# A change to a kernel

A Trainium2 kernel in Tile for eight cores. Each change is traced through the code before it is run; then its result is given, and at the end why.

## The inputs

From the reference program:

~~~python
kernel_name = 'mk_seq_preln_d2_jaxref_r4_dcb6ec'
~~~

The reference program's inputs, by name, type and shape, before any split over the cores:

~~~text
L0_attn_x: bfloat16 [16, 512, 256]
L0_attn_Wqkv: bfloat16 [256, 768]
L0_attn_Wout: bfloat16 [256, 256]
L0_ffn_Wr: bfloat16 [8, 256]
L0_ffn_br: bfloat16 [8]
L0_ffn_Wl1: bfloat16 [8, 256, 1024]
L0_ffn_bl1: bfloat16 [8, 1024]
L0_ffn_Wl2: bfloat16 [8, 512, 256]
L0_ffn_bl2: bfloat16 [8, 256]
L0_ffn_biases_N: bfloat16 [8]
L1_attn_Wq: bfloat16 [256, 256]
L1_attn_bq: bfloat16 [256]
L1_attn_Wk: bfloat16 [256, 256]
L1_attn_bk: bfloat16 [256]
L1_attn_Wv: bfloat16 [256, 256]
L1_attn_bv: bfloat16 [256]
L1_attn_Wo: bfloat16 [256, 256]
L1_attn_bo: bfloat16 [256]
L1_ffn_weight: bfloat16 [256, 256]
~~~

## The kernel

This version passes the check below.

~~~python
import numpy as np
import ml_dtypes
from concourse import mybir
BF = mybir.dt.bfloat16
F32 = mybir.dt.float32
AF = mybir.ActivationFunctionType
ALU = mybir.AluOpType
AX = mybir.AxisListType
T = 512
NT = 4
D = 256
H = 16
E = 8
LIM = 60.0
LAG = 2
def input_shard_spec():
    return {"L0_attn_x": (("core_a", "core_b", "hbm"), None, None)}
def _tables():
    t = np.arange(T, dtype=np.float64)
    half = 8
    theta = 1.0 / 10000.0 ** (np.arange(half) / half)
    fr = np.concatenate([theta, theta])[:, None] * t[None, :]
    cs0 = np.concatenate([np.cos(fr), np.sin(fr)], 0)
    inv = 1.0 / 10000.0 ** (np.arange(0, 16, 2) / 16)
    fr1 = np.repeat(inv, 2)[:, None] * t[None, :]
    base = (np.arange(0, 16, 2) + 0.4 * 16) / (1.4 * 16)
    power = (t - T // 2) / 512.0
    sc = base[:, None] ** power[None, :]
    sc = np.concatenate([sc, sc], 0)
    csq = np.concatenate([np.cos(fr1) * sc, np.sin(fr1) * sc], 0)
    csk = np.concatenate([np.cos(fr1) / sc, np.sin(fr1) / sc], 0)
    f = np.concatenate([np.tile(a, (4, 1)) for a in (cs0, csq, csk)] + [np.tile(np.arange(8.0), (128, 1))], 1).astype(np.float32)
    ident = np.eye(128)
    k = np.arange(128)[:, None]
    q = np.arange(128)[None, :]
    m1 = (q >= k) * 1.0
    m2 = (k > q) * 1.0
    i16 = np.eye(16)
    dup = np.kron(np.eye(4), np.block([[i16, i16], [i16, i16]]))
    ind = np.kron(np.eye(4), np.ones((32, 1)))
    ind8 = np.kron(np.eye(8), np.ones((16, 1)))
    b = np.concatenate([ident, m1, m2, m1, dup, ind, ind8], 1).astype(ml_dtypes.bfloat16)
    return f, b
def kernel(tc, ins, outs):
    nc = tc.nc
    ftab, btab = _tables()
    ftab_d = nc.inline_tensor(ftab, name="ftab")
    btab_d = nc.inline_tensor(btab, name="btab")
    x_d = ins["L0_attn_x"]
    PE, DVE, ACT, POOL, SP = nc.tensor, nc.vector, nc.scalar, nc.gpsimd, nc.sync
    from contextlib import ExitStack
    with ExitStack() as st:
        cp = st.enter_context(tc.sbuf_pool(name="const", bufs=1))
        wk = st.enter_context(tc.sbuf_pool(name="work", bufs=2))
        ps_mm = st.enter_context(tc.psum_pool(name="psmm", bufs=8))
        def mmt(shape, dt=F32):
            return ps_mm.tile(shape, dt, name="mm", tag="mm")
        def rows(name, ap):
            return ap.rearrange("(k p) n -> p k n", p=128)
        xin = [cp.tile([128, NT, D], BF, name=f"xin{s}") for s in range(2)]
        bt = cp.tile([128, 652], BF, name="bt")
        wqkv = cp.tile([128, 2, 768], BF, name="wqkv")
        ft = cp.tile([128, 3, T], F32, name="ft")
        iota8 = cp.tile([128, E], F32, name="iota8")
        wout = cp.tile([128, 2, D], BF, name="wout")
        w1 = [cp.tile([128, 2, 1024], BF, name=f"w1_{e}") for e in range(E)]
        w2 = [cp.tile([128, 4, D], BF, name=f"w2_{e}") for e in range(E)]
        wl_n = cp.tile([128, 4, 2, D], BF, name="wl_n")
        wf_n = cp.tile([128, 2, D], BF, name="wf_n")
        wr_n = cp.tile([E, D], BF, name="wr_n")
        brow = cp.tile([1, 16], BF, name="brow")
        bl1_n = cp.tile([64, 128], BF, name="bl1_n")
        bl2 = cp.tile([E, D], BF, name="bl2")
        bqk_r = cp.tile([8, 4, 32], BF, name="bqk_r")
        bkT = cp.tile([128, 2], BF, name="bkT")
        bo_r = cp.tile([1, D], BF, name="bo_r")
        bk_n = cp.tile([2, 128], BF, name="bk_n")
        xv = x_d.rearrange("s (t p) d -> s p t d", p=128)
        SP.dma_start(out=xin[0][:], in_=xv[0])
        SP.dma_start(out=wqkv[:], in_=ins["L0_attn_Wqkv"].rearrange("(k p) n -> p k n", p=128))
        SP.dma_start(out=bt[:], in_=btab_d[:, :])
        SP.dma_start(out=ft[:, 0], in_=ftab_d[:, 0:T])
        SP.dma_start(out=xin[1][:], in_=xv[1])
        SP.dma_start(out=wout[:], in_=ins["L0_attn_Wout"].rearrange("(k p) n -> p k n", p=128))
        SP.dma_start(out=iota8[:], in_=ftab_d[:, 3 * T : 3 * T + E])
        SP.dma_start(out=wr_n[:], in_=ins["L0_ffn_Wr"][:, :])
        SP.dma_start(out=bl1_n[:], in_=ins["L0_ffn_bl1"].rearrange("e (c p) -> (e c) p", p=128))
        SP.dma_start(out=brow[:, 0:8], in_=ins["L0_ffn_br"][None, :])
        SP.dma_start(out=brow[:, 8:16], in_=ins["L0_ffn_biases_N"][None, :])
        SP.dma_start(out=bl2[:], in_=ins["L0_ffn_bl2"][:, :])
        for e in range(2):
            SP.dma_start(out=w1[e][:], in_=ins["L0_ffn_Wl1"][e].rearrange("(k p) n -> p k n", p=128))
            SP.dma_start(out=w2[e][:], in_=ins["L0_ffn_Wl2"][e].rearrange("(k p) n -> p k n", p=128))
        for i, n in enumerate(("Wq", "Wv", "Wk", "Wo")):
            SP.dma_start(out=wl_n[:, i], in_=ins["L1_attn_" + n].rearrange("(k p) n -> p k n", p=128))
        SP.dma_start(out=bqk_r[0:4, :, 0:16], in_=ins["L1_attn_bq"].rearrange("(c h j) -> c h j", c=4, h=4))
        SP.dma_start(out=bqk_r[4:8, :, 0:16], in_=ins["L1_attn_bv"].rearrange("(c h j) -> c h j", c=4, h=4))
        SP.dma_start(out=bk_n[:], in_=ins["L1_attn_bk"].rearrange("(a p) -> a p", p=128))
        SP.dma_start(out=bo_r[:], in_=ins["L1_attn_bo"][None, :])
        SP.dma_start(out=wf_n[:], in_=ins["L1_ffn_weight"].rearrange("(k p) n -> p k n", p=128))
        SP.dma_start(out=ft[:, 1:3], in_=ftab_d[:, T : 3 * T].rearrange("p (a t) -> p a t", a=2))
        for e in range(2, E):
            SP.dma_start(out=w1[e][:], in_=ins["L0_ffn_Wl1"][e].rearrange("(k p) n -> p k n", p=128))
            SP.dma_start(out=w2[e][:], in_=ins["L0_ffn_Wl2"][e].rearrange("(k p) n -> p k n", p=128))
        ident, M12, M121, dup, ind = bt[:, 0:128], bt[:, 128:384], bt[:, 128:512], bt[:, 512:640], bt[:, 640:644]
        ind8 = bt[:, 644:652]
        M1, M2121 = bt[:, 128:256], bt[:, 256:512]
        ones16 = cp.tile([H, 1], F32, name="ones16")
        DVE.memset(ones16[:], 1.0)
        ok0 = cp.tile([8, 2], F32, name="ok0")
        ok = cp.tile([H, 2], F32, name="ok")
        flag = cp.tile([1, 1], mybir.dt.int32, name="flag")
        ones_r = cp.tile([1, 128], BF, name="ones_r")
        DVE.memset(ones_r[:], 1.0)
        nhalf = cp.tile([128, NT], F32, name="nhalf")
        DVE.memset(nhalf[:], -0.5)
        etile = cp.tile([128, NT], F32, name="etile")
        DVE.memset(etile[:], float(np.exp(1.0)))
        filler = cp.tile([128, T], BF, name="filler")
        DVE.memset(filler[:], 0.0)
        keep_warm = [True]
        def warm(out):
            if keep_warm[0]:
                PE.matmul(out, lhsT=filler[:, 0:128], rhs=filler[:, 0 : out.shape[1]], start=True, stop=True)
        def spin(n):
            p = mmt([128, T])
            for _ in range(n):
                warm(p[:, 0:376])
        spin(13)
        def transp_half(src, xT, tp):
            pt = mmt([128, 2, 256], BF)
            for i in range(2):
                for k in range(2):
                    PE.transpose(pt[:, k, i * 128 : (i + 1) * 128], src[:, i, k * 128 : (k + 1) * 128], ident)
            DVE.tensor_copy(xT[:, :, tp * 256 : (tp + 1) * 256], pt[:])
        class Norm:
            def __init__(self, xs):
                self.xs = xs
                self.mv = wk.tile([128, NT, 2], F32, name="mv", bufs=5)
                self.rstd = wk.tile([128, NT], F32, name="rstd", bufs=5)
                self.xT = wk.tile([128, 2, T], BF, name="xT", bufs=3)
                self.xn = {}
            def moments(self, tp):
                st6 = wk.tile([128, 2, 6], F32, name="st6", bufs=4)
                for i in range(2):
                    DVE.bn_stats(st6[:, i], self.xs[:, tp * 2 + i])
                for i in range(2):
                    DVE.bn_aggr(self.mv[:, tp * 2 + i], st6[:, i])
                r = self.rstd[:, tp * 2 : tp * 2 + 2]
                DVE.tensor_scalar_add(r, self.mv[:, tp * 2 : tp * 2 + 2, 1], 1e-5)
                POOL.tensor_tensor(r, r, nhalf[:, 0:2], ALU.pow)
            def scale(self, tp):
                self.xn[tp] = o = wk.tile([128, 2, D], BF, name="xn", bufs=5)
                for i in range(2):
                    t = tp * 2 + i
                    DVE.tensor_scalar(o[:, i], self.xs[:, t], self.mv[:, t, 0:1], self.rstd[:, t : t + 1], ALU.subtract, ALU.mult)
            def transposed(self, tp):
                transp_half(self.xn[tp], self.xT, tp)
            def steps(self, tp):
                self.moments(tp)
                yield "mom"
                self.scale(tp)
                yield "ln"
                self.transposed(tp)
                yield "xT"
        def attn(s, layer, xs, xo, mask_eng, exact=False):
            if layer == 0:
                wqk, wv, wo, bias, scale, local = wqk0f, wqkv[:, :, 512:768], wout, None, 0.25, True
                tabq = tabk = ft[:, 0]
            else:
                wqk, wv, wo, bias, scale, local = wqk1f, wvo1[:, 0], wvo1[:, 1], bqkT, 1.0 / 16.0, False
                tabq, tabk = ft[:, 1], ft[:, 2]
            ln = va = q32 = kd = on = nmax = oT = mT = None
            guard = layer == 1 and not exact
            def pre(tp):
                nonlocal ln, va, q32, kd, on, nmax, oT
                if tp == 0:
                    ln = Norm(xs)
                yield from ln.steps(tp)
                if tp == 0:
                    va = wk.tile([128, NT, H, 17], BF, name="va")
                    q32 = wk.tile([128, 4, T], BF, name="q32")
                    kd = wk.tile([128, 4, T], BF, name="kd")
                    on = wk.tile([128, NT, D], BF, name="on")
                    oT = wk.tile([128, 2, T], BF, name="oT")
                    if guard:
                        nmax = wk.tile([128, 2, H], BF, name="nmax")
                    POOL.memset(va[:, :, :, 16:17], 1.0)
                proj(0, tp)
                yield "p0"
                dupk(0, tp)
                yield "d0"
                vproj(tp)
                yield "v"
                proj(1, tp)
                yield "p1"
                dupk(1, tp)
                if exact:
                    for c in (2, 3):
                        proj(c, tp)
                        dupk(c, tp)
                yield "d1"
            def half(tp):
                return slice(tp * 256, tp * 256 + 256)
            sqs = {}
            kts = {}
            def squares(c):
                sqs[c] = sq = wk.tile([128, 2, T], BF, name="sq", tag="sq", bufs=2)
                for w, src in ((0, q32), (1, kd)):
                    POOL.tensor_tensor(sq[:, w], src[:, c], src[:, c], ALU.mult)
            def norms(c):
                sq = sqs.pop(c)
                p = mmt([128, 2, 4, NT])
                for w in range(2):
                    for t in range(NT):
                        PE.matmul(p[:, w, :, t], lhsT=sq[:, w, t * 128 : (t + 1) * 128], rhs=ind, start=True, stop=True)
                DVE.tensor_reduce(nmax[:, :, c * 4 : c * 4 + 4], p[:], axis=AX.X, op=ALU.max)
            def verdict():
                p = mmt([H, 2, 128], BF)
                for w in range(2):
                    PE.transpose(p[:, w], nmax[:, w], ident)
                m2 = wk.tile([H, 2], F32, name="m2")
                DVE.tensor_reduce(m2[:], p[:], axis=AX.X, op=ALU.max)
                DVE.tensor_tensor(m2[:, 0:1], m2[:, 0:1], m2[:, 1:2], ALU.mult)
                DVE.tensor_scalar(ok[:, s : s + 1], m2[:, 0:1], (LIM / scale) ** 2, None, ALU.is_le)
            def rowmax():
                rm = wk.tile([128, NT, H], F32, name="rm", bufs=1)
                for h in range(H):
                    b, c = 32 * (h % 4), h // 4
                    for t in range(NT):
                        k0 = max(0, t - 1) * 128 if local else 0
                        n = (t + 1) * 128 - k0
                        p = mmt([128, T])
                        PE.matmul(p[:, 0:n], lhsT=q32[b : b + 32, c, t * 128 : (t + 1) * 128], rhs=kd[b : b + 32, c, k0 : k0 + n], start=True, stop=True, tile_position=(b, 0))
                        sc = wk.tile([128, T], F32, name="sc", tag="xf", bufs=1)
                        DVE.tensor_copy(sc[:, 0:n], p[:, 0:n])
                        POOL.affine_select(out=sc[:, n - 128 : n], in_=sc[:, n - 128 : n], pattern=[[-1, 128]], compare_op=ALU.is_ge, fill=-3.0e38, base=0, channel_multiplier=1)
                        if local and n > 128:
                            POOL.affine_select(out=sc[:, 0:128], in_=sc[:, 0:128], pattern=[[1, 128]], compare_op=ALU.is_ge, fill=-3.0e38, base=-1, channel_multiplier=-1)
                        DVE.tensor_reduce(rm[:, t, h : h + 1], sc[:, 0:n], axis=AX.X, op=ALU.max)
                DVE.tensor_scalar_mul(rm[:], rm[:], -1.0)
                hi = wk.tile([128, NT, 4, 32], BF, name="rmh", tag="sq", bufs=2)
                mT = wk.tile([128, 2, T], BF, name="rmT", bufs=1)
                DVE.memset(hi[:], 0.0)
                rm4 = rm[:][:, :, None, :].to_broadcast([128, NT, 4, H])
                for w in range(2):
                    DVE.tensor_copy(hi[:, :, :, 0:H], rm4)
                    p = mmt([128, T], BF)
                    for t in range(NT):
                        PE.transpose(p[:, t * 128 : (t + 1) * 128], hi[:, t].rearrange("p g h -> p (g h)"), ident)
                    DVE.tensor_copy(mT[:, w], p[:])
                    DVE.tensor_tensor(rm[:], rm[:], hi[:, :, 0, 0:H], ALU.subtract)
                return mT
            def proj(c, tp):
                kts[c, tp] = wk.tile([128, 256], BF, name="kt", bufs=6)
                for dst, tab, w in ((kts[c, tp][:], tabk, 1), (q32[:, c, half(tp)], tabq, 0)):
                    p = mmt([128, 256])
                    for k in range(2):
                        PE.matmul(p[:], lhsT=wqk[:, k, w, c * 128 : (c + 1) * 128], rhs=ln.xT[:, k, half(tp)], start=(k == 0), stop=(k == 1))
                    if bias is None:
                        DVE.tensor_tensor(dst, p[:], tab[:, half(tp)], ALU.mult)
                    else:
                        DVE.scalar_tensor_tensor(dst, p[:], bias[:, w * 4 + c : w * 4 + c + 1], tab[:, half(tp)], ALU.add, ALU.mult)
            def dupk(c, tp):
                p = mmt([128, 256])
                PE.matmul(p[:], lhsT=dup, rhs=kts.pop((c, tp))[:], start=True, stop=True)
                ACT.activation(kd[:, c, half(tp)], p[:], AF.Copy)
            def vproj(tp):
                p = mmt([128, 2, D])
                for i in range(2):
                    t = tp * 2 + i
                    for k in range(2):
                        PE.matmul(p[:, i], lhsT=ln.xT[:, k, t * 128 : (t + 1) * 128], rhs=wv[:, k], start=(k == 0), stop=(k == 1))
                ACT.activation(va[:, tp * 2 : tp * 2 + 2, :, 0:16], p[:].rearrange("p i (h j) -> p i h j", j=16), AF.Copy)
            if local:
                groups = [[[(0, 0, 256, 0), (1, 128, 256, 256)]], [[(1, 256, 384, 0), (2, 256, 512, 128), (3, 384, 512, 384)]]]
            else:
                groups = [[[(0, 0, 256, 0), (1, 128, 256, 256)]], [[(0, 256, 512, 0), (1, 256, 512, 256)], [(2, 256, 512, 0), (3, 384, 512, 256)]]]
            steps = [(hf, c, hp, gi) for hf in range(2) for c in range(4) for hp in range(2) for gi in range(len(groups[hf]))]
            scq = {}
            ocs = {}
            ptiles = {}
            def keep_causal(v, n):
                POOL.affine_select(out=v, in_=v, pattern=[[0, 2], [0, n], [1, 128]] if n > 1 else [[0, 2], [1, 128]], compare_op=ALU.is_ge, fill=0.0, base=0, channel_multiplier=-1)
            def keep_window(v, n):
                POOL.affine_select(out=v, in_=v, pattern=[[0, 2], [0, n], [-1, 128]] if n > 1 else [[0, 2], [-1, 128]], compare_op=ALU.is_ge, fill=0.0, base=-1, channel_multiplier=1)
            def scores(i):
                hf, c, hp, gi = steps[i]
                scs = [mmt([128, T]) for r in range(2)]
                for kb, q0, q1, col in groups[hf][gi]:
                    for r in range(2):
                        b = 32 * (hp * 2 + r)
                        o = scs[r][:, col : col + q1 - q0]
                        PE.matmul(o, lhsT=kd[b : b + 32, c, kb * 128 : (kb + 1) * 128], rhs=q32[b : b + 32, c, q0:q1], start=True, stop=not exact, tile_position=(b, 0))
                        if exact:
                            h = c * 4 + hp * 2 + r
                            sel = ident[b : b + 32, b + h : b + h + 1].to_broadcast([32, 128])
                            for w in range(2):
                                PE.matmul(o, lhsT=sel, rhs=mT[b : b + 32, w, q0:q1], start=False, stop=w == 1, tile_position=(b, 0))
                scq[i] = scs
            def probs(i):
                hf, c, hp, gi = steps[i]
                g = groups[hf][gi]
                ncol = g[-1][3] + g[-1][2] - g[-1][1]
                scs = scq.pop(i)
                pt = wk.tile([128, 2, T], BF, name="pt", tag="pt", bufs=9)
                for r in range(2):
                    ACT.activation(pt[:, r, 0:ncol], scs[r][:, 0:ncol], AF.Exp, scale=scale)
                eng = DVE if (mask_eng == "both" and hp == 0 and (c % 2 == 0 or not local)) or (i >= len(steps) - 2 and not exact) else POOL
                v = pt[:].rearrange("p r (n m) -> p r n m", m=128)
                if local and eng is DVE:
                    m = (M121, M2121)[hf]
                    for r in range(2):
                        DVE.tensor_tensor(pt[:, r, 0:256], pt[:, r, 0:256], m[:, 0:256], ALU.mult)
                        DVE.tensor_tensor(pt[:, r, 256:ncol], pt[:, r, 256:ncol], m[:, 0 : ncol - 256], ALU.mult)
                elif local and hf == 0:
                    keep_causal(v[:, :, 0:3:2], 2)
                    keep_window(v[:, :, 1], 1)
                elif local:
                    keep_window(v[:, :, 0:3:2], 2)
                    keep_causal(v[:, :, 1:4:2], 2)
                elif ncol == 384 and eng is DVE:
                    for r in range(2):
                        w = v[:, r, 0:3:2]
                        DVE.tensor_tensor(w, w, M1[:, None, :].to_broadcast([128, 2, 128]), ALU.mult)
                elif ncol == 384:
                    keep_causal(v[:, :, 0:3:2], 2)
                for r in range(2):
                    for kb, q0, q1, col in g:
                        for qb in range(q0 // 128, q1 // 128):
                            ptiles[hf, c, hp, r, kb, qb] = (pt[:, r], col + qb * 128 - q0)
            def values(i):
                hf, c, hp, gi = steps[i]
                if (hf, c) not in ocs:
                    ocs[hf, c] = mmt([128, T])
                warm(ocs[hf, c][:, 136:T])
                oc = ocs[hf, c][:, 0:136].rearrange("p (q h j) -> p q h j", q=2, h=4)
                for r in range(2):
                    hl = hp * 2 + r
                    for q in range(2):
                        qb = hf * 2 + q
                        kbs = [kb for kb in range(NT) if (hf, c, hp, r, kb, qb) in ptiles]
                        for j, kb in enumerate(kbs):
                            ptt, col = ptiles[hf, c, hp, r, kb, qb]
                            PE.matmul(oc[:, q, hl], lhsT=ptt[:, col : col + 128], rhs=va[:, kb, c * 4 + hl], start=(j == 0), stop=(j == len(kbs) - 1))
                if hp == 1:
                    rec = wk.tile([128, 2, 4], F32, name="rec")
                    DVE.reciprocal(rec[:], oc[:, :, :, 16])
                    DVE.tensor_tensor(
                        on[:, hf * 2 : hf * 2 + 2, c * 64 : (c + 1) * 64].rearrange("p t (h j) -> p t h j", j=16),
                        oc[:, :, :, 0:16],
                        rec[:][:, :, :, None].to_broadcast([128, 2, 4, 16]),
                        ALU.mult,
                    )
            def output(tp):
                p = mmt([128, 2, D])
                for i in range(2):
                    t = tp * 2 + i
                    for k in range(2):
                        PE.matmul(p[:, i], lhsT=oT[:, k, t * 128 : (t + 1) * 128], rhs=wo[:, k], start=(k == 0), stop=(k == 1))
                DVE.tensor_tensor(xo[:, tp * 2 : tp * 2 + 2], p[:], xs[:, tp * 2 : tp * 2 + 2], ALU.add)
            def main():
                nonlocal mT
                if exact:
                    mT = rowmax()
                scores(0)
                yield "sc0"
                pend = []
                for i, (hf, c, hp, gi) in enumerate(steps):
                    if i + 1 < len(steps):
                        scores(i + 1)
                    if not exact and i in (0, 2, 8, 10):
                        proj(2 + i % 8 // 2, i // 8)
                    probs(i)
                    if not exact and i in (1, 3, 9, 11):
                        dupk(2 + i % 8 // 2, i // 8)
                    if bias is not None and i in (1, 2, 9, 10):
                        t = (i - 1) % 8 + i // 8 * 2
                        POOL.tensor_tensor(xs[:, t], xs[:, t], boe[:], ALU.add)
                    if guard and i in (8, 11, 14, 17):
                        squares((i - 8) // 3)
                    if guard and i in (11, 14, 17, 20):
                        norms((i - 11) // 3)
                    if guard and i == 21:
                        verdict()
                    while pend and pend[0] + LAG <= i:
                        values(pend.pop(0))
                    if gi == len(groups[hf]) - 1:
                        pend.append(i)
                    if i == 10:
                        transp_half(on[:, 0:2], oT, 0)
                    if i == 11:
                        output(0)
                    yield "exp"
                while pend:
                    values(pend.pop(0))
                    yield "val"
                transp_half(on[:, 2:4], oT, 1)
                yield "oT"
                output(1)
                yield "out"
            return pre(0), pre(1), main()
        def router(xT, xloT, tp):
            shp = [128, 2, E]
            p = mmt(shp)
            for i in range(2):
                n = 0
                for src, o in ((xT, tp * 256), (xloT, 0)):
                    for k in range(2):
                        PE.matmul(p[:, i], lhsT=src[:, k, o + i * 128 : o + (i + 1) * 128], rhs=wrT[:, k], start=(n == 0), stop=(n == 3))
                        n += 1
            l = wk.tile(shp, F32, name="lg")
            lb = wk.tile(shp, F32, name="lb")
            DVE.tensor_tensor(l[:], p[:], brb[:, None, 0:8].to_broadcast(shp), ALU.add)
            DVE.tensor_tensor(lb[:], l[:], brb[:, None, 8:16].to_broadcast(shp), ALU.add)
            m8 = wk.tile([128, 2, 8], F32, name="m8")
            i8 = wk.tile([128, 2, 8], mybir.dt.uint32, name="i8")
            for t in range(2):
                DVE.max(m8[:, t], lb[:, t])
            for t in range(2):
                DVE.max_index(i8[:, t], m8[:, t], lb[:, t])
            yield
            fi = wk.tile([128, 2, 2], F32, name="fi")
            DVE.tensor_copy(fi[:], i8[:, :, 0:2])
            o1 = wk.tile(shp, F32, name="o1")
            o2 = wk.tile(shp, F32, name="o2")
            io = iota8[:, None, :].to_broadcast(shp)
            DVE.tensor_tensor(o1[:], io, fi[:, :, 0:1].to_broadcast(shp), ALU.is_equal)
            DVE.tensor_tensor(o2[:], io, fi[:, :, 1:2].to_broadcast(shp), ALU.is_equal)
            POOL.tensor_tensor(lb[:], o2[:], o1[:], ALU.subtract)
            POOL.tensor_tensor(l[:], l[:], lb[:], ALU.mult)
            yield
            w = wk.tile([128, 2], F32, name="lm")
            DVE.reduce_sum(w[:], l[:], axis=AX.X)
            POOL.tensor_tensor(w[:], etile[:, 0:2], w[:], ALU.pow)
            POOL.tensor_scalar_add(w[:], w[:], 1.0)
            yield
            DVE.reciprocal(w[:], w[:])
            ew = wk.tile(shp, F32, name="ew")
            POOL.tensor_tensor(lb[:], lb[:], w[:][:, :, None].to_broadcast(shp), ALU.mult)
            POOL.tensor_tensor(ew[:], o2[:], lb[:], ALU.subtract)
            ewb = wk.tile(shp, BF, name="ewb")
            POOL.tensor_copy(ewb[:], ew[:])
            yield ew
            pT = mmt([E, 256], BF)
            for t in range(2):
                PE.transpose(pT[:, t * 128 : (t + 1) * 128], ewb[:, t], ident)
            ewT = wk.tile([E, 256], BF, name="ewT")
            DVE.tensor_copy(ewT[:], pT[:])
            yield ewT
        def moe(s, xs):
            ln = None
            def pre(tp):
                nonlocal ln
                if tp == 0:
                    ln = Norm(xs)
                yield from ln.steps(tp)
            def main():
                for tp in range(2):
                    hi = ln.xn[tp]
                    rt = None
                    for g in range(2):
                        hs = []
                        for e in range(4 * g, 4 * g + 4):
                            h = wk.tile([128, 4, 256], BF, name="h", bufs=6)
                            hs.append(h)
                            for c in range(4):
                                ab = mmt([128, 2, 256])
                                for i in range(2):
                                    for k in range(2):
                                        PE.matmul(ab[:, i], lhsT=w1[e][:, k, i * 512 + c * 128 : i * 512 + (c + 1) * 128], rhs=ln.xT[:, k, tp * 256 : tp * 256 + 256], start=(k == 0), stop=(k == 1))
                                sl = wk.tile([128, 256], BF, name="sl", bufs=4)
                                ACT.activation(sl[:], ab[:, 0], AF.Silu, bias=bl1T[:, e, c : c + 1])
                                DVE.scalar_tensor_tensor(h[:, c], ab[:, 1], bl1T[:, e, 4 + c : 5 + c], sl[:], ALU.add, ALU.mult)
                                n = e * 4 + c
                                if n == 0:
                                    xf = wk.tile([128, 2, D], F32, name="xf", bufs=1)
                                    lo = wk.tile([128, 2, D], BF, name="xlo", bufs=1)
                                    nb = wk.tile([128, 2], F32, name="nb")
                                    DVE.scalar_tensor_tensor(nb[:], ln.mv[:, tp * 2 : tp * 2 + 2, 0], -1.0, ln.rstd[:, tp * 2 : tp * 2 + 2], ALU.mult, ALU.mult)
                                if n in (1, 3):
                                    i = n // 2
                                    t = tp * 2 + i
                                    ACT.activation(xf[:, i], xs[:, t], AF.Identity, bias=nb[:, i : i + 1], scale=ln.rstd[:, t : t + 1])
                                    POOL.tensor_tensor(lo[:, i], xf[:, i], hi[:, i], ALU.subtract)
                                if n == 6:
                                    xloT = wk.tile([128, 2, 256], BF, name="xloT", bufs=1)
                                    transp_half(lo, xloT, 0)
                                if n == 8:
                                    rt = router(ln.xT, xloT, tp)
                                    next(rt)
                                if n in (9, 11):
                                    next(rt)
                                if n == 14:
                                    ew = next(rt)
                                if n == 20:
                                    ewT = next(rt)
                                yield "w1"
                        if g == 1:
                            p = mmt([128, 2, D])
                            for i in range(2):
                                PE.matmul(p[:, i], lhsT=ewT[:, i * 128 : (i + 1) * 128], rhs=bl2[:], start=True, stop=True)
                            DVE.tensor_tensor(xs[:, tp * 2 : tp * 2 + 2], p[:], xs[:, tp * 2 : tp * 2 + 2], ALU.add)
                        for e in range(4 * g, 4 * g + 4):
                            h = hs[e % 4]
                            p = mmt([128, 2, D])
                            for i in range(2):
                                for c in range(4):
                                    PE.matmul(p[:, i], lhsT=h[:, c, i * 128 : (i + 1) * 128], rhs=w2[e][:, c], start=(c == 0), stop=(c == 3))
                            for i in range(2):
                                t = tp * 2 + i
                                DVE.scalar_tensor_tensor(xs[:, t], p[:, i], ew[:, i, e : e + 1], xs[:, t], ALU.mult, ALU.add)
                            yield "w2"
            return pre(0), pre(1), main()
        wqk0 = cp.tile([128, 2, 2, H, 32], BF, name="wqk0")
        for k in range(2):
            src = wqkv[:, k, 0:512].rearrange("p (w h j) -> p w h j", w=2, j=16)
            ACT.activation(wqk0[:, k, :, :, 0:16], src, AF.Copy)
            ACT.activation(wqk0[:, k, :, :, 16:24], src[:, :, :, 8:16], AF.Copy, scale=-1.0)
            ACT.activation(wqk0[:, k, :, :, 24:32], src[:, :, :, 0:8], AF.Copy)
        wqk0f = wqk0[:].rearrange("p k w h j -> p k w (h j)")
        xa = [cp.tile([128, NT, D], F32, name=f"xa{s}") for s in range(2)]
        wrT = cp.tile([128, 2, E], BF, name="wrT")
        brb = cp.tile([128, 16], F32, name="brb")
        bl1T = cp.tile([128, E, 8], F32, name="bl1T")
        def prep_moe():
            p = mmt([128, 2, E], BF)
            for k in range(2):
                PE.transpose(p[:, k], wr_n[:, k * 128 : (k + 1) * 128], ident[0:E, 0:E])
            DVE.tensor_copy(wrT[:], p[:])
            p = mmt([128, 16])
            PE.matmul(p[:], lhsT=ones_r[:], rhs=brow[:], start=True, stop=True)
            DVE.tensor_copy(brb[:], p[:])
            p = mmt([128, 64], BF)
            PE.transpose(p[:], bl1_n[:], ident[0:64, 0:64])
            DVE.tensor_copy(bl1T[:].rearrange("p e c -> p (e c)"), p[:])
        def bound0():
            p = mmt([128, 2, 2, 128])
            for w in range(2):
                for c in range(2):
                    for k in range(2):
                        a = wqkv[:, k, w * 256 + c * 128 : w * 256 + c * 128 + 128]
                        PE.matmul(p[:, w, c], lhsT=a, rhs=a, start=(k == 0), stop=(k == 1))
            g = wk.tile([128, 2, 2, 128], BF, name="g", tag="sq", bufs=2)
            ACT.activation(g[:], p[:], AF.Square)
            p = mmt([8, 2, 2, 128])
            PE.matmul(p[:].rearrange("h w c n -> h (w c n)"), lhsT=ind8, rhs=g[:].rearrange("p w c n -> p (w c n)"), start=True, stop=True)
            gs = wk.tile([8, 4, 8, 16], F32, name="gs", bufs=1)
            mask = ident[0:8, 0:8]
            DVE.tensor_tensor(gs[:], p[:].rearrange("h w c (n j) -> h (w c) n j", j=16), mask[:, None, :, None].to_broadcast([8, 4, 8, 16]), ALU.mult)
            f4 = wk.tile([8, 2, 2], F32, name="f4", bufs=1)
            DVE.tensor_reduce(f4[:].rearrange("h w c -> h (w c)"), gs[:].rearrange("h a n j -> h a (n j)"), axis=AX.X, op=ALU.add)
            DVE.tensor_tensor(f4[:, 0], f4[:, 0], f4[:, 1], ALU.mult)
            DVE.tensor_scalar(ok0[:], f4[:, 0], (LIM / 64.0) ** 4, None, ALU.is_le)
        wqk1 = cp.tile([128, 2, 2, H, 32], BF, name="wqk1")
        wvo1 = cp.tile([128, 2, 2, D], BF, name="wvo1")
        wqk1f = wqk1[:].rearrange("p k w h j -> p k w (h j)")
        bqkT = cp.tile([128, 8], F32, name="bqkT")
        boe = cp.tile([128, D], F32, name="boe")
        scf = cp.tile([128, 3], F32, name="scf")
        wfT = cp.tile([128, 2, D], BF, name="wfT")
        def prep_l1():
            for i in range(4):
                for k in range(2):
                    p = mmt([128, D], BF)
                    for o in range(2):
                        PE.transpose(p[:, o * 128 : (o + 1) * 128], wl_n[:, i, o, k * 128 : (k + 1) * 128], ident)
                    if i < 2:
                        ACT.activation(wqk1[:, k, i, :, 0:16], p[:].rearrange("p (h j) -> p h j", j=16), AF.Copy)
                        src = p[:].rearrange("p (h j two) -> p h j two", h=H, two=2)
                        dst = wqk1[:, k, i, :, 16:32].rearrange("p h (j two) -> p h j two", two=2)
                        ACT.activation(dst[:, :, :, 0], src[:, :, :, 1], AF.Copy, scale=-1.0)
                        ACT.activation(dst[:, :, :, 1], src[:, :, :, 0], AF.Copy)
                    else:
                        ACT.activation(wvo1[:, i - 2, k], p[:], AF.Copy)
                    yield
            bsrc = bqk_r[:, :, 0:16].rearrange("p h (j two) -> p h j two", two=2)
            bdst = bqk_r[:, :, 16:32].rearrange("p h (j two) -> p h j two", two=2)
            DVE.tensor_scalar_mul(bdst[:, :, :, 0], bsrc[:, :, :, 1], -1.0)
            DVE.tensor_copy(bdst[:, :, :, 1], bsrc[:, :, :, 0])
            yield
            p = mmt([128, 8], BF)
            PE.transpose(p[:], bqk_r[:].rearrange("p h j -> p (h j)"), ident[0:8, 0:8])
            DVE.tensor_copy(bqkT[:], p[:])
            p = mmt([128, 2], BF)
            PE.transpose(p[:], bk_n[:], ident[0:2, 0:2])
            DVE.tensor_copy(bkT[:], p[:])
            yield
            p = mmt([128, D])
            for k in range(2):
                PE.matmul(p[:], lhsT=bkT[:, k : k + 1].to_broadcast([128, 128]), rhs=wvo1[:, 1, k], start=(k == 0), stop=False)
            PE.matmul(p[:], lhsT=ones_r[:], rhs=bo_r[:], start=False, stop=True)
            DVE.tensor_copy(boe[:], p[:])
            yield
        def prep_ffn():
            wab = cp.tile([128, 1], F32, name="wab")
            DVE.tensor_reduce(wab[:], wf_n[:].rearrange("p k n -> p (k n)"), axis=AX.X, op=ALU.add, apply_absolute_value=True)
            onesf = cp.tile([128, 128], F32, name="onesf")
            POOL.memset(onesf[:], 1.0)
            yield
            p = mmt([128, 1])
            PE.matmul(p[:], lhsT=onesf[:], rhs=wab[:], start=True, stop=True)
            DVE.tensor_scalar(scf[:, 0:1], p[:], 1.0 / 65536.0, 1e-5, ALU.mult, ALU.max)
            DVE.tensor_scalar_mul(scf[:, 1:2], scf[:, 0:1], 0.5)
            DVE.tensor_scalar_mul(scf[:, 2:3], scf[:, 0:1], -0.5)
            yield
            t1 = cp.tile([128, 2, D], BF, name="t1")
            t2 = cp.tile([128, 2, D], BF, name="t2")
            DVE.tensor_scalar(t1[:], wf_n[:], scf[:, 1:2], None, ALU.is_gt)
            DVE.tensor_scalar(t2[:], wf_n[:], scf[:, 2:3], None, ALU.is_lt)
            DVE.tensor_tensor(t1[:], t1[:], t2[:], ALU.subtract)
            yield
            for k in range(2):
                p = mmt([128, D], BF)
                for o in range(2):
                    PE.transpose(p[:, o * 128 : (o + 1) * 128], t1[:, o, k * 128 : (k + 1) * 128], ident)
                ACT.activation(wfT[:, k], p[:], AF.Copy)
            yield
        mine = [cp.tile([128, NT * D], BF, name="mine0")] + [cp.tile([128, 2 * D + 16 * h], BF, name=f"mine1{h}") for h in range(2)]
        POOL.memset(mine[2][:, 2 * D :], 0.0)
        def ffn(s, xs):
            ln = Norm(xs)
            for tp in range(2):
                yield from ln.steps(tp)
                xT = ln.xT
                p = mmt([128, 2, D])
                for i in range(2):
                    t = tp * 2 + i
                    for k in range(2):
                        PE.matmul(p[:, i], lhsT=xT[:, k, t * 128 : (t + 1) * 128], rhs=wfT[:, k], start=(k == 0), stop=(k == 1))
                dst = mine[0][:, tp * 512 : tp * 512 + 512] if s == 0 else mine[1 + tp][:, 0:512]
                DVE.scalar_tensor_tensor(dst.rearrange("p (t d) -> p t d", d=D), p[:], scf[:, 0:1], xs[:, tp * 2 : tp * 2 + 2], ALU.mult, ALU.add)
                yield "ffn"
        GROUP = [list(range(8))]
        every = [nc.dram_tensor("every0", [8, 128, NT * D], BF, kind="Internal").ap()]
        every += [cp.tile([128, 8, 2 * D + 16 * h], BF, name=f"every1{h}")[:] for h in range(2)]
        ov = outs[0].rearrange("(r s) (t p) d -> s p r t d", s=2, p=128)
        def flags():
            p = mmt([1, 1])
            oks = [ok0[:, 0:1], ok0[:, 1:2], ok[:, 0:1], ok[:, 1:2]]
            for i, a in enumerate(oks):
                PE.matmul(p[:], lhsT=ones16[0 : a.shape[0]], rhs=a, start=(i == 0), stop=(i == 3))
            DVE.tensor_scalar(mine[2][0:1, 2 * D : 2 * D + 1], p[:], 3 * H - 0.5, None, ALU.is_lt)
        def send(cc, j):
            cc.remote_dma_broadcast_einops(every[j], mine[j][:], remote_sem=cc.sems[j], repeat="R p f -> S R p f" if j == 0 else "R p f -> S p R f")
        def store(j):
            for r in range(8):
                if j == 0:
                    SP.dma_start(out=ov[0][:, r], in_=every[0][r].rearrange("p (t d) -> p t d", d=D))
                else:
                    SP.dma_start(out=ov[1][:, r, j * 2 - 2 : j * 2], in_=every[j][:, r, 0 : 2 * D].rearrange("p (t d) -> p t d", d=D))
        def collect(cc, j):
            cc.wait_inc(cc.sems[j], 16, acquire=[every[j]])
            store(j)
        def drain(gen, n=None):
            k = 0
            for _ in gen:
                k += 1
                if n is not None and k >= n:
                    return
        def until(gen, what, cnt=1):
            for y in gen:
                if y == what:
                    cnt -= 1
                    if cnt == 0:
                        return
        def w1s(m, n=8):
            for _ in range(n):
                next(m)
        def mix(m, a, first=True):
            if first:
                w1s(m)
            done = False
            k = 0
            while not done or k < 4:
                if not done:
                    done = next(a) == "norm"
                if k < 4:
                    next(m)
                    k += 1
        ENGINES = {mybir.EngineType.Activation, mybir.EngineType.PE, mybir.EngineType.DVE, mybir.EngineType.Pool}
        with tc.manual_schedule(engines=ENGINES):
            a0p, a0q, a0 = attn(0, 0, xin[0], xa[0], "both")
            b0p, b0q, b0 = attn(1, 0, xin[1], xa[1], "pool")
            a1p, a1q, a1 = attn(0, 1, xa[0], xa[0], "pool")
            b1p, b1q, b1 = attn(1, 1, xa[1], xa[1], "both")
            map_, maq, ma = moe(0, xa[0])
            mbp, mbq, mb = moe(1, xa[1])
            fa, fb = ffn(0, xa[0]), ffn(1, xa[1])
            pl1, pf = prep_l1(), prep_ffn()
            def run(*gens):
                for g in gens:
                    next(g)
            def side(m, n, *gens):
                gens = list(gens)
                for _ in range(n):
                    next(m)
                    if gens:
                        g = gens.pop(0)
                        if g is not None:
                            next(g, None)
                assert not gens
            run(a0p, a0p, a0q, a0p, a0q, a0p, a0p, a0q, a0)
            run(a0p, b0p, a0p, b0p, a0p)
            prep_moe()
            run(a0, a0q, a0, a0q, a0, a0q, a0, a0q, a0)
            bound0()
            run(a0q, a0, b0p, a0, b0q, a0, b0q, a0, b0p, a0, b0q, a0, b0p, a0, b0p, map_, a0, b0p, map_, a0, b0p, map_, a0)
            run(a0)
            keep_warm[0] = False
            N = None
            side(ma, 16, a0, a0, a0, N, a0, maq, b0q, maq, b0q, maq, b0q, N, b0q, N, b0q, b0)
            run(ma, b0, ma, b0, ma, b0, b0, ma, b0, b0)
            side(ma, 16, N, pl1, pl1, pl1, pl1, pl1, pl1, pl1, pl1)
            run(ma, b0, ma, b0, b0, ma, b0, ma, b0, b0)
            side(ma, 16, N, mbp, pl1, mbp, pl1, mbp, pl1, a1p, pl1, a1p, N, a1p)
            drain(pl1)
            run(ma, b0, ma, b0, ma, b0, ma, b0)
            side(ma, 16, b0, b0, b0, N, b0, mbq, a1p, mbq, a1p, mbq, a1p, N, a1p, N, a1p, a1)
            run(ma, a1, ma, a1, ma, a1, a1, ma, a1)
            side(mb, 16, a1q, None, a1q, None, a1q, None, a1q, None, a1q, None, a1q, None, a1q, None, a1q)
            run(a1, mb, a1, mb, a1, a1, mb, a1, mb)
            side(mb, 16, None, pf, None, pf, None, pf, None, pf)
            drain(pf)
            run(a1, mb, a1, mb, a1, a1, mb, a1, mb, a1)
            side(mb, 16, b1p, None, b1p, None, None, b1p, None, b1p, None, b1p, None, b1p, None, b1p, None, b1p)
            run(a1, mb, a1, mb, a1, a1, mb, a1, a1, mb, a1)
            side(mb, 16)
            run(a1, mb, b1, mb, a1, b1, mb, a1, b1, mb, b1q, a1)
            keep_warm[0] = True
            run(b1, b1q, b1, b1q, b1, b1q, b1q, b1, b1q, b1q, b1, b1q, b1, fa, b1, fa, b1, fa, b1, fa, b1, fa, b1, fa, b1, fa, b1, fa)
        with tc.collective(replica_groups=GROUP, shared_outs=every, sems=3) as cc:
            with tc.manual_schedule(engines=ENGINES):
                send(cc, 0)
                run(fb, b1, fb, b1, fb, b1, fb)
                send(cc, 1)
                run(b1, b1)
                collect(cc, 0)
                run(b1)
                collect(cc, 1)
                run(b1)
                flags()
                until(b1, "val")
                spin(3)
                until(b1, "oT")
                spin(3)
                until(b1, "out")
                spin(3)
                next(fb)
                spin(10)
                until(fb, "xT")
                spin(3)
                drain(fb)
                send(cc, 2)
                collect(cc, 2)
        DVE.tensor_reduce(flag[:], every[2][0:1, :, 2 * D], axis=AX.X, op=ALU.max)
        with tc.If(nc.values_load(flag[0:1, 0:1], min_val=0, max_val=1) > 0):
            for s in range(2):
                for gens in (attn(s, 0, xin[s], xa[s], "pool", exact=True), moe(s, xa[s]), attn(s, 1, xa[s], xa[s], "pool", exact=True)):
                    for g in gens:
                        drain(g)
                drain(ffn(s, xa[s]))
            with tc.collective(replica_groups=GROUP, shared_outs=every, sems=3) as cc:
                for j in range(3):
                    send(cc, j)
                for j in range(3):
                    collect(cc, j)
~~~

## The check

Each version is built for the chip and then run in the instruction-level simulator with its race detector on. The run must end, and the outputs must be finite and agree with the reference within bounds. A version can fail by a data race, a semaphore race, a deadlock, NaN or inf, wrong values, a read of memory that it has not written, or a refusal by the build. The simulator fills memory that was never written with NaN and refuses most reads of bytes that still belong to an earlier tile. Tile gives a tile its slot at its first write; tiles of one tag take their slots in the order in which the code first writes them, while other ready work may be reordered; a deadlock over slots is found when the kernel is built.

## Change 1, to the kernel above

~~~diff
--- before.py
+++ after.py
@@ -616,8 +616,8 @@
                     PE.transpose(p[:, o * 128 : (o + 1) * 128], t1[:, o, k * 128 : (k + 1) * 128], ident)
                 ACT.activation(wfT[:, k], p[:], AF.Copy)
             yield
-        mine = [cp.tile([128, NT * D], BF, name="mine0")] + [cp.tile([128, 2 * D + 16 * h], BF, name=f"mine1{h}") for h in range(2)]
-        POOL.memset(mine[2][:, 2 * D :], 0.0)
+        mine = [cp.tile([128, 2 * D + (16 if j == 3 else 0)], BF, name=f"mine{j}") for j in range(4)]
+        POOL.memset(mine[3][:, 2 * D :], 0.0)
         def ffn(s, xs):
             ln = Norm(xs)
             for tp in range(2):
@@ -628,27 +628,25 @@
                     t = tp * 2 + i
                     for k in range(2):
                         PE.matmul(p[:, i], lhsT=xT[:, k, t * 128 : (t + 1) * 128], rhs=wfT[:, k], start=(k == 0), stop=(k == 1))
-                dst = mine[0][:, tp * 512 : tp * 512 + 512] if s == 0 else mine[1 + tp][:, 0:512]
+                dst = mine[s * 2 + tp][:, 0 : 2 * D]
                 DVE.scalar_tensor_tensor(dst.rearrange("p (t d) -> p t d", d=D), p[:], scf[:, 0:1], xs[:, tp * 2 : tp * 2 + 2], ALU.mult, ALU.add)
                 yield "ffn"
         GROUP = [list(range(8))]
-        every = [nc.dram_tensor("every0", [8, 128, NT * D], BF, kind="Internal").ap()]
-        every += [cp.tile([128, 8, 2 * D + 16 * h], BF, name=f"every1{h}")[:] for h in range(2)]
+        every = [nc.dram_tensor(f"every{j}", [8, 128, 2 * D], BF, kind="Internal").ap() for j in range(2)]
+        every += [cp.tile([128, 8, 2 * D + 16 * h], BF, name=f"every{2 + h}")[:] for h in range(2)]
         ov = outs[0].rearrange("(r s) (t p) d -> s p r t d", s=2, p=128)
         def flags():
             p = mmt([1, 1])
             oks = [ok0[:, 0:1], ok0[:, 1:2], ok[:, 0:1], ok[:, 1:2]]
             for i, a in enumerate(oks):
                 PE.matmul(p[:], lhsT=ones16[0 : a.shape[0]], rhs=a, start=(i == 0), stop=(i == 3))
-            DVE.tensor_scalar(mine[2][0:1, 2 * D : 2 * D + 1], p[:], 3 * H - 0.5, None, ALU.is_lt)
+            DVE.tensor_scalar(mine[3][0:1, 2 * D : 2 * D + 1], p[:], 3 * H - 0.5, None, ALU.is_lt)
         def send(cc, j):
-            cc.remote_dma_broadcast_einops(every[j], mine[j][:], remote_sem=cc.sems[j], repeat="R p f -> S R p f" if j == 0 else "R p f -> S p R f")
+            cc.remote_dma_broadcast_einops(every[j], mine[j][:], remote_sem=cc.sems[j], repeat="R p f -> S R p f" if j < 2 else "R p f -> S p R f")
         def store(j):
             for r in range(8):
-                if j == 0:
-                    SP.dma_start(out=ov[0][:, r], in_=every[0][r].rearrange("p (t d) -> p t d", d=D))
-                else:
-                    SP.dma_start(out=ov[1][:, r, j * 2 - 2 : j * 2], in_=every[j][:, r, 0 : 2 * D].rearrange("p (t d) -> p t d", d=D))
+                src = every[j][r] if j < 2 else every[j][:, r, 0 : 2 * D]
+                SP.dma_start(out=ov[j // 2][:, r, j % 2 * 2 : j % 2 * 2 + 2], in_=src.rearrange("p (t d) -> p t d", d=D))
         def collect(cc, j):
             cc.wait_inc(cc.sems[j], 16, acquire=[every[j]])
             store(j)
@@ -679,7 +677,7 @@
                     next(m)
                     k += 1
         ENGINES = {mybir.EngineType.Activation, mybir.EngineType.PE, mybir.EngineType.DVE, mybir.EngineType.Pool}
-        with tc.manual_schedule(engines=ENGINES):
+        with tc.collective(replica_groups=GROUP, shared_outs=every, sems=4) as cc, tc.manual_schedule(engines=ENGINES):
             a0p, a0q, a0 = attn(0, 0, xin[0], xa[0], "both")
             b0p, b0q, b0 = attn(1, 0, xin[1], xa[1], "pool")
             a1p, a1q, a1 = attn(0, 1, xa[0], xa[0], "pool")
@@ -723,45 +721,45 @@
             side(mb, 16, None, pf, None, pf, None, pf, None, pf)
             drain(pf)
             run(a1, mb, a1, mb, a1, a1, mb, a1, mb, a1)
-            side(mb, 16, b1p, None, b1p, None, None, b1p, None, b1p, None, b1p, None, b1p, None, b1p, None, b1p)
+            side(mb, 16, b1p, fa, b1p, fa, N, b1p, fa, b1p, fa, b1p, N, b1p, N, b1p, N, b1p)
+            send(cc, 0)
             run(a1, mb, a1, mb, a1, a1, mb, a1, a1, mb, a1)
             side(mb, 16)
+            collect(cc, 0)
             run(a1, mb, b1, mb, a1, b1, mb, a1, b1, mb, b1q, a1)
             keep_warm[0] = True
-            run(b1, b1q, b1, b1q, b1, b1q, b1q, b1, b1q, b1q, b1, b1q, b1, fa, b1, fa, b1, fa, b1, fa, b1, fa, b1, fa, b1, fa, b1, fa)
-        with tc.collective(replica_groups=GROUP, shared_outs=every, sems=3) as cc:
-            with tc.manual_schedule(engines=ENGINES):
-                send(cc, 0)
-                run(fb, b1, fb, b1, fb, b1, fb)
-                send(cc, 1)
-                run(b1, b1)
-                collect(cc, 0)
-                run(b1)
-                collect(cc, 1)
-                run(b1)
-                flags()
-                until(b1, "val")
-                spin(3)
-                until(b1, "oT")
-                spin(3)
-                until(b1, "out")
-                spin(3)
-                next(fb)
-                spin(10)
-                until(fb, "xT")
-                spin(3)
-                drain(fb)
-                send(cc, 2)
-                collect(cc, 2)
-        DVE.tensor_reduce(flag[:], every[2][0:1, :, 2 * D], axis=AX.X, op=ALU.max)
+            run(b1, b1q, b1, b1q, b1, b1q, b1q, b1, b1q, b1q, b1, b1q, b1, fa, b1, fa, b1, fa, b1, fa)
+            send(cc, 1)
+            run(fb, b1, fb, b1, fb, b1, fb)
+            send(cc, 2)
+            run(b1, b1)
+            collect(cc, 1)
+            run(b1, b1)
+            collect(cc, 2)
+            run(b1, b1)
+            flags()
+            until(b1, "val")
+            spin(3)
+            until(b1, "oT")
+            spin(3)
+            until(b1, "out")
+            spin(3)
+            next(fb)
+            spin(10)
+            until(fb, "xT")
+            spin(3)
+            drain(fb)
+            send(cc, 3)
+            collect(cc, 3)
+        DVE.tensor_reduce(flag[:], every[3][0:1, :, 2 * D], axis=AX.X, op=ALU.max)
         with tc.If(nc.values_load(flag[0:1, 0:1], min_val=0, max_val=1) > 0):
             for s in range(2):
                 for gens in (attn(s, 0, xin[s], xa[s], "pool", exact=True), moe(s, xa[s]), attn(s, 1, xa[s], xa[s], "pool", exact=True)):
                     for g in gens:
                         drain(g)
                 drain(ffn(s, xa[s]))
-            with tc.collective(replica_groups=GROUP, shared_outs=every, sems=3) as cc:
-                for j in range(3):
+            with tc.collective(replica_groups=GROUP, shared_outs=every, sems=4) as cc:
+                for j in range(4):
                     send(cc, j)
-                for j in range(3):
+                for j in range(4):
                     collect(cc, j)
~~~

### Trace

1. The diff, hunk by hunk.
 - `mine`: four tiles of 512 columns, the last with 16 more; the memset moves to `mine[3]`.
 - `ffn`: `dst` becomes `mine[s * 2 + tp][:, 0 : 2 * D]`.
 - `every`: two DRAM tensors [8, 128, 512], two SBUF tiles [128, 8, 512] and [128, 8, 528].
 - `flags`: writes `mine[3]`. `send`: layout chosen by `j < 2`. `store`: indices `j // 2`, `j % 2 * 2`.
 - The collective now wraps the whole manual schedule, with `sems=4`.
 - Schedule: four `fa` steps move into the third `mb` side; `send(cc, 0)` and `collect(cc, 0)` move earlier; the tail's `b1` steps are rearranged.
 - Flag reduce reads `every[3]`; the exact branch loops over four.

2. Buffers. SBUF `mine` was 2048 + 1024 + 1056 = 4128 bytes per partition; now it is 3*1024 + 1056 = 4128. The SBUF part of `every` is unchanged. No space question.

3. Shapes in `send` and `store`. For j=1, `every[1][r]` is [128, 512], viewed as p t d with t=2, and the target is `ov[0][:, r, 2:4]`. For j=3, `every[3][:, r, 0:512]` goes to `ov[1][:, r, 2:4]`. For j=2, columns 0:2. Each output block is written once. These fit.

4. Is `mine[0]` complete at `send(cc, 0)`? `ffn` yields mom, ln, xT, ffn per half. The side list holds `b1p, fa, b1p, fa, N, b1p, fa, b1p, fa, b1p, N, b1p, N, b1p, N, b1p`: 16 entries, 8 `b1p`, 4 `fa`. The fourth `fa` step writes `mine[0]`. `drain(pf)` stands two lines above, so `wfT` and `scf` exist. Complete.

5. Does `fa` read `xa[0]` rows 0:2 after `a1` has updated them? `output(0)` runs at i=11, and main yields `sc0` first, so i=k is yield k+2 and i=11 is yield 13. `a1` yields before that side: 1 in the `ma` side, then 5, 5 and 6, which is 17, so i=15 is done. The update precedes the read. `a1` has 28 yields in all (1 + 24 + 1 val + oT + out): 17 + 7 + 4 = 28, so `output(1)` is also done before the last four `fa` steps. This count also confirms the numbering.

6. Tag `xT`, 3 buffers. At the first write of the `fa` tile, `mb` still needs its own (its second half is running) and `b1` has just taken one; `a1` read its last at i=10, already past. Three live. Later `fb` takes one while `b1` and `fa` hold theirs, with `mb` finished. Slots suffice. `mv` and `rstd` have 5, `xn` 5; live counts are at most 4.

7. Now `b1`. Before the `keep_warm` line, `run(a1, mb, b1, mb, a1, b1, mb, a1, b1, mb, b1q, a1)` gives 3 yields: sc0, i=0, i=1. The next run in the new text is `b1, b1q, b1, b1q, b1, b1q, b1q, b1, b1q, b1q, b1, b1q` with 5 `b1`, then four pairs `b1, fa`, so 9. Total 12, and the last step run is i=10. In the old text there were eight pairs: 3 + 13 = 16, i=14.

8. What does the first `fb` step see? `run(fb, b1, fb, b1, fb, b1, fb)` calls `moments(0)` on `xa[1]` rows 0 and 1. The `b1` call with i=11, which holds `output(0)`, comes after it. So `bn_stats` is traced before `DVE.tensor_tensor(xo[:, tp * 2 : tp * 2 + 2], p[:], xs[...], ALU.add)`. Tile orders conflicting accesses by program order, so there is no race: the mean and rstd belong to the row before the attention residual, while `scale(0)`, one step later, reads the row after it. The normalised rows of the second sequence are wrong; how far off depends on the size of the attention term, which the code does not show.

9. The shortage carries on. After that run `b1` stands at 15 yields; `run(b1, b1)` before `collect(cc, 1)` gives 17; the one before `collect(cc, 2)` gives 19; the one before `flags()` gives 21. Yield 21 is i=19. Where is `ok[:, 1:2]` written? Only in `verdict()`, by `DVE.tensor_scalar(ok[:, s : s + 1], ...)`, called at `if guard and i == 21`, yield 23. `norms(3)` waits for i=20 as well. In the old text: 16 + 3 + 2 + 1 + 1 = 23, so `flags()` followed `verdict()` exactly.

10. Could anything else fill that column? `ok = cp.tile([H, 2], F32, name="ok")` has no memset; `a1` writes column 0 only. `flags()` runs `PE.matmul(p[:], lhsT=ones16[...], rhs=a, ...)` with `a = ok[:, 1:2]`. No producer is recorded yet for those bytes, so nothing makes the matmul wait for the later `verdict`; the later write only waits for this read. The PE queue in manual schedule takes the matmul in place. It therefore reads 16 words that were never written, which the simulator holds as NaN. The tile is in a `bufs=1` pool under its own name, so no earlier tile's data stands there.

11. Consequence past the read. The PSUM sum becomes NaN; `is_lt` would most likely give 0 and hide it from the outputs. The read itself is the offence.

12. Remaining places. `send(cc, 2)` comes after four `fb` steps, so `mine[2]` is written. `send(cc, 1)` follows all eight `fa` steps. `until(b1, "val")` still finds a val, since the generator is only at i=19. `next(fb)` for the second half follows "out". `send(cc, 3)` follows `drain(fb)` and `flags`. Each `collect` waits on its own semaphore for 16. How the collective behaves around the long manual schedule is not in the printed lines.

13. Weighing. Two faults: statistics of `fb` taken two steps early, met only when the outputs are compared, and `flags()` reading `ok[:, 1:2]` two steps before its only writer, met during the run on every schedule. The second should come first: a read of memory never written, with NaN in the flag sum as its possible other face. The forecast is failure by that read.

Verdict before the run: it reads memory that it has not written, or goes out of bounds (chance of passing: 4 in 100).

### Result

The version read memory that it had not written, or went out of bounds.

~~~text
concourse.bass_interp.WorkerFailure: Worker process crashed during simulation: 1 (exit code 1), 2 (exit code 1), 3 (exit code 1), 4 (exit code 1), 6 (exit code 1), 8 (exit code 1)
Worker 1 raised RuntimeError: Attempt to read data for sbuf tensor ok_177 (id: 41) accessed memory that's uninitialized
(The other workers' errors are in this exception's `raised`, and on stderr.)
~~~

## Trying a fix

Steps 9 and 10 found it: `ok_177` is the `ok` tile, and `flags()` reads `ok[:, 1:2]` at yield 21, before `verdict()` at yield 23. Two `b1` steps ahead of `send(cc, 1)` supply what is missing and also mend step 8's early statistics, which need yield 13.

~~~diff
--- before.py
+++ after.py
@@ -729,5 +729,5 @@
             run(a1, mb, b1, mb, a1, b1, mb, a1, b1, mb, b1q, a1)
             keep_warm[0] = True
-            run(b1, b1q, b1, b1q, b1, b1q, b1q, b1, b1q, b1q, b1, b1q, b1, fa, b1, fa, b1, fa, b1, fa)
+            run(b1, b1q, b1, b1q, b1, b1q, b1q, b1, b1q, b1q, b1, b1q, b1, fa, b1, fa, b1, fa, b1, fa, b1, b1)
             send(cc, 1)
             run(fb, b1, fb, b1, fb, b1, fb)
~~~

`b1` stands at 14 yields before the first `fb` step, past `output(0)` at 13, and at 23 before `flags()`, as in the passing kernel. `until(b1, "val")` still finds its yield at 26. No tile is added, and `xT` keeps three live tiles at most. The risk left is the collective held open over the whole schedule, with its early `send` and `collect`, which this fault may have hidden. Chance of passing: 85 in 100.

The patched version passed the check.

The run confirms that two more `b1` steps let `verdict()` fill `ok[:, 1:2]` before `flags()` reads it; the patched version was not run on a chip. The placement also puts `output(0)` before the first `fb` step, an effect no run tested alone. It cures the fault. It gives up part of the early send: both steps now stand before `send(cc, 1)`, which needs only the eight `fa` steps; they could stand just after it.

## Why change 1 failed

A read traced before its first writer has nothing to wait for. The checker refuses unwritten memory, by the message; the order comes from the code. The eight `b1, fa` pairs protected it: 3 + 13 + 3 + 2 + 1 + 1 = 23. A chip would be harmed, by the code: the fallback decision would rest on whatever bytes the column held, against the threshold 47.5 for a full sum of 48.

The trace in hindsight. The forecast before the run was right, and step 9 decided it.

Step 13 is false in "statistics of `fb` taken two steps early". By step 7's own count `i` = 10 had run and `output(0)` sits at `i` = 11, so it was one `b1` step early.

Step 12 is false in "Each `collect` waits on its own semaphore for 16". `wait_inc` executes nothing; this core's later reads and writes of `every[j]` wait, among them the DMAs of `store(j)` and, for `every[3]`, also the `DVE.tensor_reduce` of the flag.

Step 6 is false in "Later `fb` takes one while `b1` and `fa` hold theirs". By step 7's count `b1` has done `i` = 10, its last read of `xT`, and `fa` has run all eight steps, so neither still needs its tile in program order. The conclusion that the slots suffice stands.

Step 8's fault, `moments(0)` before the residual add, is real by the code, and the patched version does not have it. Its effect was not run. Step 11's "would most likely give 0" is a guess, not run. Step 12's doubt about the long collective is settled for the simulator by the patched version, which passed with it.

To carry over. When a change reorders hand-interleaved generators, recount each generator's `next` calls up to every line that consumes a value produced inside it, and compare with the step that writes that value. Here both `flags()` and the first `fb` step depended on such a count.
